# Attention inner loop: score and PV steps per key tile, three score banks and three ring banks, weighted interleaving of steps

A Trainium2 kernel in raw Bass, reviewed for correctness before it was run.

## The reference

~~~python
import numpy as np
import jax
import jax.numpy as jnp
def _softmax(x, axis=-1):
    return jax.nn.softmax(x, axis=axis)
def _gelu(x):
    return jax.nn.gelu(x, approximate=True)
def _silu(x):
    return jax.nn.silu(x)
def _sigmoid(x):
    return jax.nn.sigmoid(x)
def _layernorm(x, axis=-1, eps=1e-05):
    m = jnp.mean(x, axis=axis, keepdims=True)
    v = jnp.var(x, axis=axis, keepdims=True)
    return (x - m) / jnp.sqrt(v + eps)
def _scatter_add(tgt, idx, src, axis=0):
    return tgt.at[idx].add(src)
def _segment_sum(src, seg, n):
    return jax.ops.segment_sum(src, seg, n)
kernel_name = 'mk_adaln_d1_jaxref_r8_b6ec93'
def setup_inputs(seed: int=0):
    np.random.seed(seed)
    _w = jnp.asarray
    def _L0_attn_setup():
        import jax, jax.numpy as jnp
        import numpy as np
        EMB = 128
        NQ = 16
        NKV = 4
        D = 64
        B, S = (1, 256)
        ROPE_BASE = 10000.0
        def _rotary(t):
            d = t.shape[-1]
            inv_freq = 1.0 / ROPE_BASE ** (jnp.arange(0, d, 2, dtype=jnp.float32) / d)
            pos = jnp.arange(t.shape[1], dtype=jnp.float32)
            ang = pos[:, None] * inv_freq[None, :]
            cos = jnp.concatenate([jnp.cos(ang), jnp.cos(ang)], axis=-1)[None, :, None, :]
            sin = jnp.concatenate([jnp.sin(ang), jnp.sin(ang)], axis=-1)[None, :, None, :]
            x1, x2 = (t[..., :d // 2], t[..., d // 2:])
            t_rot = jnp.concatenate([-x2, x1], axis=-1)
            return t * cos + t_rot * sin
        key = jax.random.key(seed)
        ks = jax.random.split(key, 5)
        std = 0.02
        return {'x': jax.random.normal(ks[0], (B, S, EMB), jnp.float32), 'Wq': jax.random.normal(ks[1], (EMB, NQ * D), jnp.float32) * std, 'bq': jnp.zeros((NQ * D,), jnp.float32), 'Wk': jax.random.normal(ks[2], (EMB, NKV * D), jnp.float32) * std, 'bk': jnp.zeros((NKV * D,), jnp.float32), 'Wv': jax.random.normal(ks[3], (EMB, NKV * D), jnp.float32) * std, 'bv': jnp.zeros((NKV * D,), jnp.float32), 'Wo': jax.random.normal(ks[4], (NQ * D, EMB), jnp.float32) * std, 'bo': jnp.zeros((EMB,), jnp.float32)}
    _L0_attn_in = _L0_attn_setup()
    def _L0_ffn_setup():
        import jax, jax.numpy as jnp
        import numpy as np
        W_SCALE = 0.02
        TOP_K = 2
        key = jax.random.key(seed)
        ks = jax.random.split(key, 5)
        B, S, H, I, E = (2, 128, 128, 512, 8)
        return {'x': jax.random.normal(ks[0], (B, S, H), dtype=jnp.float32), 'gate': jax.random.normal(ks[1], (H, E), dtype=jnp.float32) * W_SCALE, 'experts_w1': jax.random.normal(ks[2], (E, H, I), dtype=jnp.float32) * W_SCALE, 'experts_w2': jax.random.normal(ks[3], (E, I, H), dtype=jnp.float32) * W_SCALE, 'experts_w3': jax.random.normal(ks[4], (E, H, I), dtype=jnp.float32) * W_SCALE}
    _L0_ffn_in = _L0_ffn_setup()
    _L0_c = _w((lambda *s: np.random.randn(*s).astype(np.float32) * 0.05)(1, 128))
    _L0_wmod = _w((lambda *s: np.random.randn(*s).astype(np.float32) * 0.05)(128, 6 * 128) * 128 ** (-0.5))
    _d = {'L0_attn_x': _L0_attn_in['x'], 'L0_attn_Wq': _L0_attn_in['Wq'], 'L0_attn_bq': _L0_attn_in['bq'], 'L0_attn_Wk': _L0_attn_in['Wk'], 'L0_attn_bk': _L0_attn_in['bk'], 'L0_attn_Wv': _L0_attn_in['Wv'], 'L0_attn_bv': _L0_attn_in['bv'], 'L0_attn_Wo': _L0_attn_in['Wo'], 'L0_attn_bo': _L0_attn_in['bo'], 'L0_ffn_gate': _L0_ffn_in['gate'], 'L0_ffn_experts_w1': _L0_ffn_in['experts_w1'], 'L0_ffn_experts_w2': _L0_ffn_in['experts_w2'], 'L0_ffn_experts_w3': _L0_ffn_in['experts_w3'], 'L0_c': _L0_c, 'L0_wmod': _L0_wmod}
    _x0 = _d['L0_attn_x']
    _d['L0_attn_x'] = jax.random.normal(jax.random.fold_in(jax.random.key(seed), 1), (1, 2048, 128), dtype=_x0.dtype)
    del _x0
    return _d
def reference(L0_attn_x, L0_attn_Wq, L0_attn_bq, L0_attn_Wk, L0_attn_bk, L0_attn_Wv, L0_attn_bv, L0_attn_Wo, L0_attn_bo, L0_ffn_gate, L0_ffn_experts_w1, L0_ffn_experts_w2, L0_ffn_experts_w3, L0_c, L0_wmod):
    def _L0_attn_ref(x, Wq, bq, Wk, bk, Wv, bv, Wo, bo):
        import jax, jax.numpy as jnp
        import numpy as np
        EMB = 128
        NQ = 16
        NKV = 4
        D = 64
        B, S = (1, 256)
        ROPE_BASE = 10000.0
        def _rotary(t):
            d = t.shape[-1]
            inv_freq = 1.0 / ROPE_BASE ** (jnp.arange(0, d, 2, dtype=jnp.float32) / d)
            pos = jnp.arange(t.shape[1], dtype=jnp.float32)
            ang = pos[:, None] * inv_freq[None, :]
            cos = jnp.concatenate([jnp.cos(ang), jnp.cos(ang)], axis=-1)[None, :, None, :]
            sin = jnp.concatenate([jnp.sin(ang), jnp.sin(ang)], axis=-1)[None, :, None, :]
            x1, x2 = (t[..., :d // 2], t[..., d // 2:])
            t_rot = jnp.concatenate([-x2, x1], axis=-1)
            return t * cos + t_rot * sin
        b, s, _ = x.shape
        g = NQ // NKV
        q = (x @ Wq + bq).reshape(b, s, NQ, D)
        k = (x @ Wk + bk).reshape(b, s, NKV, D)
        v = (x @ Wv + bv).reshape(b, s, NKV, D)
        q = _rotary(q)
        k = _rotary(k)
        qg = q.reshape(b, s, NKV, g, D)
        scale = 1.0 / jnp.sqrt(jnp.float32(D))
        logits = jnp.einsum('bqhgd,bkhd->bhgqk', qg, k) * scale
        causal = jnp.tril(jnp.ones((s, s), bool))
        logits = jnp.where(causal, logits, jnp.float32(-1e+30))
        w = jax.nn.softmax(logits, axis=-1)
        out = jnp.einsum('bhgqk,bkhd->bqhgd', w, v).reshape(b, s, NQ * D)
        return out @ Wo + bo
    def _L0_ffn_ref(x, gate, experts_w1, experts_w2, experts_w3):
        import jax, jax.numpy as jnp
        import numpy as np
        W_SCALE = 0.02
        TOP_K = 2
        E = experts_w1.shape[0]
        router_logits = jnp.einsum('bsh,he->bse', x, gate)
        routing_weights, selected = jax.lax.top_k(router_logits, TOP_K)
        routing_weights = jax.nn.softmax(routing_weights, axis=-1)
        onehot = jax.nn.one_hot(selected, E, dtype=x.dtype)
        tok_w = jnp.einsum('bsk,bske->bse', routing_weights, onehot)
        g = jnp.einsum('bsh,ehi->ebsi', x, experts_w1)
        u = jnp.einsum('bsh,ehi->ebsi', x, experts_w3)
        hid = jax.nn.silu(g) * u
        eo = jnp.einsum('ebsi,eih->ebsh', hid, experts_w2)
        out = jnp.einsum('ebsh,bse->bsh', eo, tok_w)
        return out
    x = L0_attn_x
    mod = (_silu(L0_c) @ L0_wmod).reshape(L0_c.shape[0], 6, 1, -1)
    sa, ca, ga, sb, cb, gb = (mod[:, 0], mod[:, 1], mod[:, 2], mod[:, 3], mod[:, 4], mod[:, 5])
    ga = (2 * (ga >= 0) - 1) * jnp.maximum(jnp.abs(ga), 0.25)
    gb = (2 * (gb >= 0) - 1) * jnp.maximum(jnp.abs(gb), 0.25)
    h = _layernorm(x, axis=-1) * (1 + ca) + sa
    x = x + ga * _L0_attn_ref(h, L0_attn_Wq, L0_attn_bq, L0_attn_Wk, L0_attn_bk, L0_attn_Wv, L0_attn_bv, L0_attn_Wo, L0_attn_bo)
    h = _layernorm(x, axis=-1) * (1 + cb) + sb
    x = x + gb * _L0_ffn_ref(h, L0_ffn_gate, L0_ffn_experts_w1, L0_ffn_experts_w2, L0_ffn_experts_w3)
    return x
_drawn_inputs = setup_inputs
def setup_inputs(seed=0):
    import zlib
    import numpy as np
    out = dict(_drawn_inputs(seed))
    spreads = {'L0_attn_bq': (0.0, 0.8),
     'L0_attn_bk': (0.0, 0.8),
     'L0_attn_bv': (0.0, 0.536),
     'L0_attn_bo': (0.0, 0.323)}
    factors = {'L0_attn_Wq': 8.0,
     'L0_attn_Wk': 8.0,
     'L0_attn_Wv': 8.0,
     'L0_attn_Wo': 3.813,
     'L0_ffn_gate': 8.0,
     'L0_ffn_experts_w1': 8.0,
     'L0_ffn_experts_w2': 8.0,
     'L0_ffn_experts_w3': 8.0}
    for name, (base, spread) in spreads.items():
        noise = np.random.default_rng([zlib.crc32(name.encode()), seed]).standard_normal(out[name].shape)
        drawn = base * np.exp(spread * noise) if base else spread * noise
        out[name] = jnp.asarray(drawn.astype(out[name].dtype))
    for name, factor in factors.items():
        out[name] = (out[name] * factor).astype(out[name].dtype)
    return out
~~~

## The kernel before

This version passed the check below.

Parts that the change does not touch are left out, as marked.

~~~python
from contextlib import ExitStack
import numpy as np
import concourse.bass as bass
from concourse import mybir
ALU = mybir.AluOpType
ACT = mybir.ActivationFunctionType
AX = mybir.AxisListType
F32 = mybir.dt.float32
F32R = mybir.dt.float32r
BF16 = mybir.dt.bfloat16
P = 128
BANK = 512
HEAD = 64
HALF = HEAD // 2
LN_EPS = 1e-5
GATE_FLOOR = 0.25
MASKED = -1e30
ROPE_BASE = 10000.0
def rotary_tables(tokens):
    inv_freq = (1.0 / np.float32(ROPE_BASE) ** (np.arange(0, HEAD, 2, dtype=np.float32) / np.float32(HEAD)))
    angle = np.arange(tokens, dtype=np.float32)[:, None] * inv_freq.astype(np.float32)[None, :]
    cos, sin = np.cos(angle).astype(np.float32), np.sin(angle).astype(np.float32)
    return cos, np.concatenate([-sin, sin], 1)
def constants(tokens, experts):
    cos, sin = rotary_tables(tokens)
    row, col = np.arange(P)[:, None], np.arange(P)[None, :]
    earlier = np.arange(experts)[None, :] < np.arange(experts)[:, None]
    return {
        "k_cos": cos,
        "k_sin": sin,
# ... lines 31 to 35 left out
def block_kernel(nc, x_in, Wq, bq, Wk, bk, Wv, bv, Wo, bo, gate, w1, w2, w3, c, wmod,
                 cos, sin, ident_in, causal_in, earlier_in, out):
    T, E = x_in.shape[1], x_in.shape[2]
    GROUPS = Wk.shape[1] // HEAD
    QH = Wq.shape[1] // HEAD // GROUPS
    PAIRS = QH // 2
    TILES = T // P
    QK = (QH + 1) * HEAD
    QKV = QK + HEAD
    NX, INNER = w1.shape[0], w1.shape[2]
    IT = INNER // P
    TB = BANK // P
    CHUNKS = TILES // TB
    SCALE = float(HEAD) ** -0.5
    assert E == P and SCALE == 0.125 and QH == 4
    PAIR_STEPS = range(CHUNKS * PAIRS)
    N_J = CHUNKS * PAIRS
    def spread(*lists):
        keyed = [(lo + (hi - lo) * (k + 0.5) / len(items), n, k, item)
                 for n, (items, lo, hi) in enumerate(lists) for k, item in enumerate(items)]
        return [item for *_, item in sorted(keyed, key=lambda x: x[:3])]
    def max_steps(J):
        ch = J % N_J // PAIRS
        steps = []
        for m in range(2):
            steps += [("max", J, m, t, b) for t in range(TB) for b in range(ch + 1)]
            steps.append(("qmax", J, m))
        return steps
    def prep_steps(ch):
        i = ch * TB
        return [("proj", i), ("proj", i + 1), ("low", i), ("proj", i + 2), ("low", i + 1), ("qk", i),
                ("proj", i + 3), ("low", i + 2), ("qk", i + 1), ("low", i + 3), ("qk", i + 2), ("qk", i + 3)]
    def tail_steps(J):
        steps = [("poolsum", J, m, J // PAIRS) for m in range(2)]
        steps += [("sum", J, m, piece) for m in range(2) for piece in range(3)]
        steps += [("rowsum", J), ("norm", J)]
        return steps + ([("out", J // PAIRS)] if J % PAIRS == PAIRS - 1 else [])
    next_maxima = [("qk", i) for i in range(TILES, TILES + TB)] + max_steps(N_J)
    i = TILES
    next_parts = [("proj", i), ("proj", i + 1), ("low", i), ("proj", i + 2), ("low", i + 1), ("proj", i + 3),
                  ("low", i + 2), ("low", i + 3)]
    lead_in = next_parts + next_maxima
    body = [("values",)]
    pending = []
    for J in PAIR_STEPS:
        ch = J // PAIRS
        main = []
        for q in range(ch + 1):
            for z in range(2):
                main += [("s", J, q, z, 0), ("s", J, q, z, 1)] + pending
                if z == 0 and q > 1:
                    main += [("poolsum", J, m, q - 1) for m in range(2)]
                pending = [("pv", J, q, z)]
        side = []
        if J > 0:
            side.append((tail_steps(J - 1), 0.0, 0.6))
        if J + 1 < N_J:
            side.append((max_steps(J + 1), 0.05, 1.0))
        if J % PAIRS == 0 and ch + 1 < CHUNKS:
            side.append((prep_steps(ch + 1), 0.0, 0.9))
        if J + 1 == N_J:
            side.append((next_parts, 0.2, 0.9))
        body += spread((main, 0.0, 1.0), *side)
    body += pending + spread((next_maxima, 0.0, 1.0), (tail_steps(N_J - 1), 0.1, 0.9))
    class Counts:
        def __init__(self, order):
# ... lines 102 to 107 left out
            self.number = number
            self.slot_at, self.engine_of = {}, []
            for x in order:
                for key, engine in {
# ... lines 112 to 114 left out
                }.get(x[0], []):
                    self.slot_at[key] = len(self.engine_of)
                    self.engine_of.append(engine)
            self.vector_links = sum((x[0] == "qmax" and x[1] % N_J >= PAIRS)
                                    + (x[0] == "sum" and x[1] >= PAIRS and x[3] == 1) + 2 * (x[0] == "rowsum")
                                    for x in order)
        def emptied(self, key):
            n = self.slot_at[key]
            return self.engine_of[n], self.engine_of[:n + 1].count(self.engine_of[n])
    QUADS = 7
    quad_of, quad_owner = {}, []
    for x in body:
        if x[0] == "s" and x[3] == 0:
            _, J, q, _, m = x
            if q < J // PAIRS or q == 0:
                quad_of[J, m, q] = len(quad_owner)
                quad_owner.append((J, m, q))
    with ExitStack() as ctx:
        def sb(name, shape, dt=F32):
            return ctx.enter_context(nc.sbuf_tensor(name, shape, dt))
        def sem(name):
            return ctx.enter_context(nc.semaphore(name))
        PS = ctx.enter_context(nc.psum_tensor("PS", [P, 8, BANK], F32))
        SCORES, RING, AV = 0, 4, 6
        ident = sb("ident", [P, P])
        ident16 = sb("ident16", [P, P], BF16)
        causal16 = sb("causal16", [P, 2, P], BF16)
        cos_sb = sb("cos_sb", [P, TILES, HALF])
        sin_sb = sb("sin_sb", [P, TILES, HEAD])
        wqkv = sb("wqkv", [P, GROUPS + 1, QKV])
        bqkv = sb("bqkv", [P, GROUPS + 1, QKV])
        wo_sb = sb("wo_sb", [P, GROUPS, PAIRS, E])
        c_sb = sb("c_sb", [P, 1])
# ... lines 148 to 151 left out
        XA = sb("XA", [P, TILES, E])
# ... lines 153 to 163 left out
        QT = sb("QT", [P, 2, QH, BANK], F32R)
        QMT = sb("QMT", [P, QH, BANK], F32R)
        KT = sb("KT", [P, 2, T], F32R)
        V = sb("V", [P, TILES, HEAD])
# ... lines 168 to 175 left out
        X = full[:, 0].rearrange("p a b -> p (a b)").rearrange("p (i e) -> p i e", e=E)
# ... lines 177 to 223 left out
        POOL_OPS = 4
        def loop_sems(n):
            k = n.number
            return [
                (proj_added, k.get("proj", 0)), (pool_chain, POOL_OPS * k.get("proj", 0)),
                (rotated_ready, k.get("proj", 0)), (pool_added, k.get("poolsum", 0)),
                (ring_filled, len(n.engine_of)), (ring_act, n.engine_of.count("act")),
                (ring_dve, n.engine_of.count("dve")), (vector_chain, n.vector_links),
                (max_ready, k.get("qmax", 0)), (scores_ready, k.get("s", 0)), (probs_ready, k.get("s", 0)),
                (pv_done, k.get("pv", 0)), (sum_ready, k.get("sum", 0) // 3),
                (attn_ready, k.get("norm", 0)), (values_ready, k.get("values", 0)),
                (parts_ready, k.get("low", 0)), (low_ready, k.get("low", 0)), (q_max_ready, k.get("low", 0)),
            ]
        ring_sem = {"act": ring_act, "dve": ring_dve}
        def ring_bank(n, width):
            return PS[:, RING + n % 2, 0:width]
        lead, loop = Counts(lead_in), Counts(body)
        UNITS = CHUNKS * IT
        @block.sync
        def _(sp):
            sp.dma_start(X[:], x_in[0].rearrange("(i p) e -> p i e", p=P)).then_inc(ld_x, 16)
            sp.dma_start(wmod_sb[:], wmod).then_inc(ld_mod, 16)
            sp.dma_start(c_sb[:], c.rearrange("a e -> e a")).then_inc(ld_mod, 16)
            sp.dma_start(ident[:], ident_in).then_inc(ld_const, 16)
            sp.dma_start(causal[:], causal_in).then_inc(ld_const, 16)
            sp.dma_start(bo_sb[:], bo.partition_broadcast(P)).then_inc(ld_const, 16)
            sp.dma_start(wo_sb[:], Wo.rearrange("(g j p) e -> p g j e", p=P, j=PAIRS)).then_inc(ld_const, 16)
            q_cols, k_cols = slice(0, QH * HEAD), slice(QH * HEAD, QK)
            for m, (w, b, at) in enumerate(((Wq, bq, q_cols), (Wk, bk, k_cols), (Wv, bv, slice(QK, QKV)))):
                w_g, b_g = w.rearrange("e (g n) -> e g n", g=GROUPS), b.rearrange("(g n) -> g n", g=GROUPS)
                for lo, n in ((0, GROUPS), (GROUPS, 1)):
                    sp.dma_start(wqkv[:, lo:lo + n, at], w_g[:, 0:n]).then_inc(ld_attn, 16)
                    sp.dma_start(bqkv[:, lo:lo + n, at], b_g[0:n].partition_broadcast(P)).then_inc(ld_attn, 16)
            sp.dma_start(cos_sb[:], cos.rearrange("(i p) d -> p i d", p=P)).then_inc(ld_attn, 16)
            sp.dma_start(sin_sb[:], sin.rearrange("(i p) d -> p i d", p=P)).then_inc(ld_attn, 16)
# ... lines 259 to 264 left out
            def end_walk(n):
                for s, count in loop_sems(n):
                    if count:
                        sp.wait_ge(s, count)
                sp.wait_ge(engine_through, 4)
                for s, count in loop_sems(n):
# ... lines 271 to 275 left out
            with sp.Fori(0, GROUPS) as g:
                end_walk(loop)
            sp.dma_start(full[:, 5, 2, 0:NX * NX], earlier_in).then_inc(ld_router, 16)
            for b in range(2):
                load_expert(b, b)
# ... lines 281 to 289 left out
        def _(pool):
# ... lines 291 to 302 left out
            for r in range(1, TB):
                last = nc.gpsimd.memset(diag[:, :, r, 0:r * P], 0.0)
            last.then_inc(pads_ready, 1)
            pool.wait_ge(ld_attn, 240)
            def walk(n, ends):
                chain[0] = 0
                for x in n.order:
                    if x[0] == "proj":
                        rotary(n, x)
                    elif x[0] == "poolsum":
                        _, J, m, q = x
                        ch = J // PAIRS
                        if q > 1:
                            pool.wait_ge(pool_added, n.at["poolsum", J, m, q - 1] + 1)
                        if q < ch:
                            pool.wait_ge(pv_done, n.at["pv", J, q, 1] + 1)
                            a, b = quad_of[J, m, q] % QUADS, quad_of[J, m, q - 1] % QUADS
                            nc.gpsimd.tensor_tensor(full[:, a], full[:, a], full[:, b], ALU.add)\
                              .then_inc(pool_added, 1)
                            continue
                        pool.wait_ge(probs_ready, n.at["s", J, ch, 1, m] + 1)
                        acc = full[:, quad_of[J, m, max(ch - 1, 0)] % QUADS]
                        if ch:
                            pool.wait_ge(pv_done, n.at["pv", J, ch - 1, 1] + 1)
                            for r in range(TB):
                                last = nc.gpsimd.tensor_tensor(acc[:, r, r * P:BANK], acc[:, r, r * P:BANK],
                                                               diag[:, m, r, r * P:BANK], ALU.add)
                        else:
                            for r in range(0, TB, 2):
                                last = nc.gpsimd.tensor_tensor(acc[:, r // 2, r * P:BANK], diag[:, m, r, r * P:BANK],
                                                               diag[:, m, r + 1, r * P:BANK], ALU.add)
                        last.then_inc(pool_added, 1)
                pool.sem_inc(engine_through, 1)
                pool.wait_ge(group_go, ends)
            def rotary(n, x):
                i = x[1] % TILES
                pool.wait_ge(proj_added, n.at[x] + 1)
                if n.at[x] >= 2:
                    pool.wait_ge(low_ready, n.at[x] - 1)
                    pool.wait_ge(q_max_ready, n.at[x] - 1)
                qk = qkv_sb[:, i % 2, :].rearrange("p (h n) -> p h n", n=HEAD)
                rc = rot_cos[:].rearrange("p (h n) -> p h n", n=HEAD)
                rs = rot_sin[:].rearrange("p (h n) -> p h n", n=HEAD)
# ... lines 346 to 350 left out
                for lo, hi in ((0, HALF), (HALF, HEAD)):
                    sn = sin_sb[:, i:i + 1, lo:hi].broadcast_to([P, QH + 1, HALF])
                    done = link(nc.gpsimd.tensor_tensor(rs[:, :, lo:hi], qk[:, :, HALF - lo:HEAD - lo], sn, ALU.mult))
                pool.wait_ge(pool_chain, done)
                done = link(nc.gpsimd.tensor_tensor(ro, rc, rs, ALU.add))
                assert chain[0] == POOL_OPS * (n.at[x] + 1)
                pool.wait_ge(pool_chain, done)
                pool.sem_inc(rotated_ready, 1)
            walk(lead, 1)
            with pool.Fori(0, GROUPS) as g:
                walk(loop, g + 2)
            def gate_w2(b):
                nc.gpsimd.tensor_tensor(w2_gated[:, b], w2_sb[:, b],
                                        gates[:, 1:2, :].broadcast_to([P, IT, E]), ALU.mult).then_inc(w2_ready, 1)
            pool.wait_ge(mod_ready, 1)
            for b in range(2):
                pool.wait_ge(ld_w[b], 48)
                gate_w2(b)
            with pool.Fori(0, NX // 2 - 1) as turn:
                e0 = turn * 2
                for b in range(2):
                    pool.wait_ge(ld_w[b], e0 * 24 + 96)
                    pool.wait_ge(y_filled, (e0 + b + 1) * CHUNKS)
                    gate_w2(b)
        @block.scalar
        def _(act):
            act.wait_ge(ld_mod, 32)
            nc.scalar.activation(silu_c[:], c_sb[:, 0:1].broadcast_to([P, P]), ACT.Silu).then_inc(silu_c_ready, 1)
            def norm(k):
                act.wait_ge(var_ready, k + 1)
                nc.scalar.activation(rstd[:], moments[:, :, 1], ACT.Sqrt).then_inc(std_ready, 1)
                if k == 0:
                    act.wait_ge(mod_ready, 1)
                for r in range(CHUNKS):
                    act.wait_ge(norm_transposed, k * CHUNKS + r + 1)
                    nc.scalar.activation(hT[:, r * TB:(r + 1) * TB, :].rearrange("p a b -> p (a b)"), PS[:, r, :],
                                         ACT.Identity, bias=modcol[:, 2 * k:2 * k + 1],
                                         scale=modcol[:, 2 * k + 1:2 * k + 2]).then_inc(hT_ready, 1)
            norm(0)
            def ring_to(n, dst, key, width, shape=None):
                slot = n.slot_at[key]
                act.wait_ge(ring_filled, slot + 1)
                src = PS[:, RING + slot % 2, 0:width]
                if shape:
                    src = src.rearrange("p (a b) -> p a b", a=shape)
                nc.scalar.activation(dst, src, ACT.Copy).then_inc(ring_act, 1)
            def exps(n, x):
                _, J, q, z, m = x
                ch = J // PAIRS
                b = SCORES + 2 * (n.at[x] % 2)
                if q < ch:
                    k = quad_of[J, m, q]
                    if z == 0 and k >= QUADS:
                        oJ, om, oq = quad_owner[k - QUADS]
                        if oq >= oJ // PAIRS - 1:
                            act.wait_ge(ring_filled, n.slot_at["rowsum", oJ] + 1)
                        else:
                            act.wait_ge(pool_added, n.at["poolsum", oJ, om, oq + 1] + 1)
                    act.wait_ge(scores_ready, n.at[x] + 1)
                    nc.scalar.activation(full[:, k % QUADS, 2 * z:2 * z + 2, :].rearrange("p a b -> p (a b)"),
                                         PS[:, b:b + 2, :].rearrange("p a b -> p (a b)"), ACT.Exp)\
                      .then_inc(probs_ready, 1)
                else:
                    if z == 0 and J > 0:
                        act.wait_ge(pv_done, n.at["pv", J - 1, (J - 1) // PAIRS, 1] + 1)
                        act.wait_ge(pool_added, n.at["poolsum", J - 1, m, (J - 1) // PAIRS] + 1)
                    act.wait_ge(scores_ready, n.at[x] + 1)
                    for r in (2 * z, 2 * z + 1):
                        last = nc.scalar.activation(diag[:, m, r, r * P:BANK], PS[:, b + r % 2, r * P:BANK], ACT.Exp)
                    last.then_inc(probs_ready, 1)
            def round_parts(n, x):
                b, ch = x[1] % TB, x[1] // TB
                act.wait_ge(rotated_ready, n.at[x] + 1)
                if ("k", x[1] - TB) in n.slot_at:
                    act.wait_ge(ring_filled, n.slot_at["k", x[1] - TB] + 1)
                q = rotated[:, b % 2, 0:QH * HEAD].rearrange("p (h n) -> p h n", n=HEAD)
                k = rotated[:, b % 2, QH * HEAD:QK].unsqueeze(1).broadcast_to([P, 2, HEAD])
                nc.scalar.copy(q_split[:, b, :, 0, :], q)
                nc.scalar.copy(k_split[:, b, 0, :].rearrange("p (a n) -> p a n", a=2), k).then_inc(parts_ready, 1)
                nc.scalar.copy(q_max[:, ch % 2, b, :, 0:HEAD], q).then_inc(q_max_ready, 1)
            def walk(n, ends):
                for x in n.order:
                    if x[0] == "low":
                        round_parts(n, x)
                    elif x[0] == "qk":
                        i = x[1] % TILES
                        ch, t = divmod(i, TB)
                        ring_to(n, QT[:, ch % 2, :, t * P:(t + 1) * P], ("q",) + x[1:], QH * P, QH)
                        ring_to(n, KT[:, :, i * P:(i + 1) * P], ("k",) + x[1:], 2 * P, 2)
                    elif x[0] == "qmax":
                        ring_to(n, QMT[:, 2 * (x[1] % PAIRS) + x[2], :], x, BANK)
                    elif x[0] == "s":
                        exps(n, x)
                    elif x[0] == "values":
                        nc.scalar.copy(V[:, 0:TB, :], V_next[:]).then_inc(values_ready, 1)
                act.sem_inc(engine_through, 1)
                act.wait_ge(group_go, ends)
            act.wait_ge(pads_ready, 1)
            walk(lead, 1)
            with act.Fori(0, GROUPS) as g:
                walk(loop, g + 2)
            norm(1)
            act.wait_ge(logits_ready, 1)
            nc.scalar.activation(tok_w[:], logits[:], ACT.Exp).then_inc(exp_logits, 1)
            with act.Fori(0, NX // 2) as turn:
                e0 = turn * 2
                for u in range(2 * UNITS):
                    act.wait_ge(gu_filled, e0 * UNITS + u + 1)
                    nc.scalar.activation(silu_g[:, u % 2, :], PS[:, 2 * (u % 2), :], ACT.Silu).then_inc(silu_ready, 1)
        @block.vector
        def _(dve):
            chain = [0]
            def link(ins):
                chain[0] += 1
                ins.then_inc(dve_chain, 1)
                dve.wait_ge(dve_chain, chain[0])
            def norm(k, source):
                for i in range(TILES):
                    last = nc.vector.bn_stats(stats[:, i, :], source[:, i, :])
# ... lines 470 to 503 left out
            dve.sem_inc(mod_ready, 1)
            norm(0, X)
            dve.wait_ge(ld_attn, 240)
            nc.vector.tensor_scalar(wqkv[:, :, 0:QH * HEAD], wqkv[:, :, 0:QH * HEAD], SCALE, None, ALU.mult)
            nc.vector.tensor_scalar(bqkv[:, :, 0:QH * HEAD], bqkv[:, :, 0:QH * HEAD], SCALE, None, ALU.mult)\
              .then_inc(q_scaled, 1)
            dve.wait_ge(q_scaled, 1)
            vlinks = [0]
            def vlink(ins):
                vlinks[0] += 1
                ins.then_inc(vector_chain, 1)
                dve.wait_ge(vector_chain, vlinks[0])
            def step(n, x, g):
                def ring_wait(key):
                    dve.wait_ge(ring_filled, n.slot_at[key] + 1)
                    return RING + n.slot_at[key] % 2
                kind = x[0]
                if kind == "proj":
                    i = x[1]
                    bank = ring_wait(x)
                    if n.at[x] >= 2:
                        dve.wait_ge(rotated_ready, n.at[x] - 1)
                    nc.vector.tensor_tensor(qkv_sb[:, i % 2, :], PS[:, bank, 0:QK],
                                            bqkv[:, bass.ds(g, 1), 0:QK].rearrange("p o n -> p (o n)"), ALU.add)\
                      .then_inc(proj_added, 1)
                    v = V[:, i, :] if i < TILES else V_next[:, i - TILES, :]
                    nc.vector.tensor_tensor(v, PS[:, bank, QK:QKV],
                                            bqkv[:, bass.ds(g, 1), QK:QKV].rearrange("p o n -> p (o n)"), ALU.add)\
                      .then_inc(ring_dve, 1)
                elif kind == "low":
                    b = x[1] % TB
                    dve.wait_ge(parts_ready, n.at[x] + 1)
# ... lines 536 to 540 left out
                elif kind == "max":
                    _, J, m, t, b = x
                    ch = J % N_J // PAIRS
                    bank = ring_wait(x)
                    width = BANK if b < ch else (t + 1) * P
                    if ch == 0:
                        nc.vector.tensor_reduce(q_max[:, 0, t, 2 * (J % PAIRS) + m, HEAD:HEAD + 1],
                                                PS[:, bank, 0:width], AX.X, ALU.max, negate=True).then_inc(ring_dve, 1)
                    else:
                        nc.vector.reduce_max(part_max[:, t, b:b + 1], PS[:, bank, 0:width], AX.X).then_inc(ring_dve, 1)
                elif kind == "qmax":
                    _, J, m = x
                    ch = J % N_J // PAIRS
                    dve.wait_ge(ring_dve, n.emptied(("max", J, m, TB - 1, ch))[1])
                    if ch:
                        vlink(nc.vector.tensor_reduce(q_max[:, ch % 2, :, 2 * (J % PAIRS) + m, HEAD],
                                                      part_max[:, :, 0:ch + 1], AX.X, ALU.max, negate=True))
                    dve.sem_inc(max_ready, 1)
                elif kind == "sum":
# ... lines 560 to 562 left out
                    if piece == 0:
                        dve.wait_ge(pool_added, n.at["poolsum", J, m, ch] + 1)
                    if ch == 0:
                        if piece == 2:
                            nc.vector.tensor_tensor(acc[:, 0, 2 * P:BANK], acc[:, 0, 2 * P:BANK],
                                                    acc[:, 1, 2 * P:BANK], ALU.add).then_inc(sum_ready, 1)
                    elif piece < 2:
                        ins = nc.vector.tensor_tensor(acc[:, piece], acc[:, piece], acc[:, piece + 2], ALU.add)
                        if piece == 1:
                            vlink(ins)
                    else:
                        nc.vector.tensor_tensor(acc[:, 0], acc[:, 0], acc[:, 1], ALU.add).then_inc(sum_ready, 1)
                elif kind == "rowsum":
                    J = x[1]
                    bank = ring_wait(x)
                    nc.vector.transpose(sum_cols[:], PS[:, bank, :]).then_inc(ring_dve, 1)
                    dve.wait_ge(ring_dve, n.emptied(x)[1])
                    vlink(nc.vector.reciprocal(inv_cols[:], sum_cols[:, 0:BANK:32]))
                    vlink(nc.vector.transpose(inv_rows[:].rearrange("p (a b) -> p a b", b=32),
                                              inv_cols[:].unsqueeze(2).broadcast_to([P, BANK // 32, 32])))
                elif kind == "norm":
                    J = x[1]
                    dve.wait_ge(pv_done, n.at["pv", J, J // PAIRS, 1] + 1)
                    nc.vector.tensor_tensor(attnT[:, J % PAIRS, :], PS[:, AV + J % 2, :], inv_rows[:], ALU.mult)\
                      .then_inc(attn_ready, 1)
                elif kind == "out":
                    bank = ring_wait(x)
                    ch = x[1]
                    rows = XA[:, ch * TB:(ch + 1) * TB, :].rearrange("p a b -> p (a b)")
                    nc.vector.tensor_tensor(rows, rows, PS[:, bank, :], ALU.add).then_inc(ring_dve, 1)
            dve.wait_ge(pads_ready, 1)
            def walk(n, g, ends):
                vlinks[0] = 0
                for x in n.order:
                    step(n, x, g + 1 if x[0] == "proj" and x[1] >= TILES else g)
                dve.sem_inc(engine_through, 1)
                dve.wait_ge(group_go, ends)
            walk(lead, -1, 1)
            with dve.Fori(0, GROUPS) as g:
                walk(loop, g, g + 2)
            norm(1, XA)
            dve.wait_ge(router_filled, 1)
            dve.wait_ge(ld_router, 16)
# ... lines 606 to 653 left out
        def _(pe):
# ... lines 655 to 659 left out
            for n, m in enumerate((0, 1, 3, 4)):
                last = nc.tensor.matmul(PS[:, 6, n:n + 1], wmod_sb[:, m * E:(m + 1) * E], silu_c[:, 0:1],
                                        start=True, stop=True)
            last.then_inc(mod_filled, 1)
            def norm(k):
                if k == 0:
                    pe.wait_ge(ld_const, 64)
                for r in range(CHUNKS):
                    pe.wait_ge(norm_ready, k * CHUNKS + r + 1)
                    for t in range(TB):
                        last = nc.tensor.transpose(PS[:, r, t * P:(t + 1) * P], X[:, r * TB + t, :], ident[:])
                    last.then_inc(norm_transposed, 1)
            norm(0)
            pe.wait_ge(ld_attn, 240)
            pe.wait_ge(hT_ready, CHUNKS)
            known = {}
            def need(s, value):
                if known.get(id(s), 0) < value:
                    known[id(s)] = value
                    pe.wait_ge(s, value)
            def step(n, x, g):
                def ring_bank(key):
                    k = n.slot_at[key]
                    if k >= 2:
                        engine = n.engine_of[k - 2]
                        need(ring_sem[engine], n.engine_of[:k - 1].count(engine))
                    return RING + k % 2
                def taken(key):
                    if key in n.slot_at:
                        engine, count = n.emptied(key)
                        need(ring_sem[engine], count)
                kind = x[0]
                if kind == "proj":
                    nc.tensor.matmul(PS[:, ring_bank(x), 0:QKV], hT[:, x[1] % TILES, :],
                                     wqkv[:, bass.ds(g, 1), :].rearrange("p o n -> p (o n)"),
                                     start=True, stop=True).then_inc(ring_filled, 1)
                elif kind == "qk":
                    i = x[1]
                    need(low_ready, n.at["low", i] + 1)
                    bank = ring_bank(("q", i))
                    for h in range(QH):
                        last = nc.tensor.transpose(PS[:, bank, h * P:(h + 1) * P],
                                                   q_split[:, i % TB, h].rearrange("p a b -> p (a b)").bitcast(F32),
                                                   ident[:])
                    last.then_inc(ring_filled, 1)
                    bank = ring_bank(("k", i))
                    for m in range(2):
                        last = nc.tensor.transpose(PS[:, bank, m * P:(m + 1) * P], k_split[:, i % TB, m].bitcast(F32),
                                                   ident[:])
                    last.then_inc(ring_filled, 1)
                elif kind == "max":
                    _, J, m, t, b = x
                    taken(("k", J // PAIRS * TB + t))
                    ch, h = J % N_J // PAIRS, 2 * (J % PAIRS) + m
                    bank = ring_bank(x)
                    last_bank = b == ch
                    w = (t + 1) * P if last_bank else BANK
                    last = nc.tensor.matmul(PS[:, bank, 0:w], QT[:, ch % 2, h, t * P:(t + 1) * P],
                                            KT[:, 0, b * BANK:b * BANK + w], start=True, stop=not last_bank)
                    if last_bank:
                        last = nc.tensor.matmul(PS[:, bank, w - P:w], ident16[:], causal16[:, 0, :],
                                                start=False, stop=True)
                    last.then_inc(ring_filled, 1)
                elif kind == "qmax":
                    _, J, m = x
                    need(max_ready, n.at[x] + 1)
                    if ("low", J // PAIRS * TB + TB - 1) in n.at:
                        need(q_max_ready, n.at["low", J // PAIRS * TB + TB - 1] + 1)
                    bank = ring_bank(x)
                    for t in range(TB):
                        last = nc.tensor.transpose(PS[:, bank, t * P:(t + 1) * P],
                                                   q_max[:, J // PAIRS % 2, t, 2 * (J % PAIRS) + m, :].bitcast(F32),
                                                   ident[:])
                    last.then_inc(ring_filled, 1)
                elif kind == "s":
                    _, J, q, z, m = x
                    ch, h, k = J // PAIRS, 2 * (J % PAIRS) + m, n.at[x]
                    taken(("k", ch * TB + TB - 1))
                    taken(("qmax", J, m))
                    if k >= 2:
                        need(probs_ready, k - 1)
                    for r in (2 * z, 2 * z + 1):
                        kt = q * TB + r
                        q0 = r * P if q == ch else 0
                        o = PS[:, SCORES + 2 * (k % 2) + r % 2, q0:BANK]
                        nc.tensor.matmul(o, KT[:, 0, kt * P:(kt + 1) * P], QT[:, ch % 2, h, q0:BANK],
                                         start=True, stop=False)
                        last = nc.tensor.matmul(o, KT[:, 1, kt * P:(kt + 1) * P], QMT[:, h, q0:BANK],
                                                start=False, stop=q < ch)
                        if q == ch:
                            last = nc.tensor.matmul(PS[:, SCORES + 2 * (k % 2) + r % 2, q0:q0 + P], ident16[:],
                                                    causal16[:, 1, :], start=False, stop=True)
                    last.then_inc(scores_ready, 1)
                elif kind == "pv":
                    _, J, q, z = x
                    ch = J // PAIRS
                    need(probs_ready, n.at["s", J, q, z, 1] + 1)
                    need(values_ready, 1)
                    if q == 0 and z == 0 and J >= 2:
                        need(attn_ready, J - 1)
                    for r in (2 * z, 2 * z + 1):
                        kt = q * TB + r
                        q0 = r * P if q == ch else 0
                        for m in range(2):
                            pT = full[:, quad_of[J, m, q] % QUADS, r, :] if q < ch else diag[:, m, r, q0:BANK]
                            last = nc.tensor.matmul(PS[HEAD * m:HEAD * (m + 1), AV + J % 2, q0:BANK], V[:, kt, :],
                                                    pT, start=(kt == 0), stop=(kt == ch * TB + TB - 1))
                    last.then_inc(pv_done, 1)
                elif kind == "rowsum":
                    J = x[1]
                    need(sum_ready, 2 * J + 2)
                    bank = ring_bank(x)
                    for m in range(2):
                        acc = full[:, quad_of[J, m, max(J // PAIRS - 1, 0)] % QUADS, 0, :]
                        last = nc.tensor.matmul(PS[HEAD * m:HEAD * (m + 1), bank, :], ones[:], acc,
                                                start=True, stop=True)
                    last.then_inc(ring_filled, 1)
                elif kind == "out":
                    ch = x[1]
                    need(attn_ready, PAIRS * (ch + 1))
                    bank = ring_bank(x)
                    for t in range(TB):
                        for j in range(PAIRS):
                            last = nc.tensor.matmul(PS[:, bank, t * P:(t + 1) * P], attnT[:, j, t * P:(t + 1) * P],
                                                    wo_sb[:, bass.ds(g, 1), j, :].rearrange("p o n -> p (o n)"),
                                                    start=(j == 0), stop=(j == PAIRS - 1))
# ... lines 786 to 835 left out
_INS = ["L0_attn_x", "L0_attn_Wq", "L0_attn_bq", "L0_attn_Wk", "L0_attn_bk", "L0_attn_Wv", "L0_attn_bv",
        "L0_attn_Wo", "L0_attn_bo", "L0_ffn_gate", "L0_ffn_experts_w1", "L0_ffn_experts_w2",
        "L0_ffn_experts_w3", "L0_c", "L0_wmod"]
_OUTS = [((1, 2048, 128), "float32")]
def kernel(**inputs):
# ... lines 841 to 848 left out
    for name, a in laid.items():
        arrays[f"in_{name}_dram"] = a
        args.append(nc.dram_tensor(f"in_{name}_dram", a.shape, _mybir.dt.from_np(a.dtype), kind="ExternalInput").ap())
    for i, (shape, dtype) in enumerate(_OUTS):
        dt = _mybir.dt.from_np(_np.dtype(dtype))
        args.append(nc.dram_tensor(f"out_{i}_dram", shape, dt, kind="ExternalOutput").ap())
# ... lines 855 to 858 left out
~~~

## The change

The score, exp and PV steps now handle one 128-key tile each instead of two. PSUM is re-divided into three single-bank score buffers, three ring buffers and the two attention accumulators, so TensorE can run further ahead of ScalarE and VectorE. The static interleaving places each step by an estimated cost rather than by its count, so that side work spreads evenly along the main stream. Semaphore counts still come from the same step lists.

~~~diff
--- before.py
+++ after.py
@@ -44,16 +44,28 @@
     QKV = QK + HEAD
     NX, INNER = w1.shape[0], w1.shape[2]
     IT = INNER // P
     TB = BANK // P
+    SCORE_BANKS, RING_BANKS = 3, 3
     CHUNKS = TILES // TB
     SCALE = float(HEAD) ** -0.5
     assert E == P and SCALE == 0.125 and QH == 4
     PAIR_STEPS = range(CHUNKS * PAIRS)
     N_J = CHUNKS * PAIRS
+    def weight(x):
+        if x[0] in ("s", "max"):
+            _, J, m, t, b = x if x[0] == "max" else (x[0], x[1], x[4], x[3], x[2])
+            part = 1.0 if b < J % N_J // PAIRS else ((t + 1) if x[0] == "max" else (TB - t)) / TB
+            return part * (2.8 if x[0] == "max" else 2.0)
+        return {"pv": 2.1, "qmax": 2.0, "proj": 3.0, "low": 3.0, "qk": 3.5, "poolsum": 0.5, "sum": 2.8,
+                "rowsum": 7.0, "norm": 2.8, "out": 8.0}[x[0]]
     def spread(*lists):
-        keyed = [(lo + (hi - lo) * (k + 0.5) / len(items), n, k, item)
-                 for n, (items, lo, hi) in enumerate(lists) for k, item in enumerate(items)]
+        keyed = []
+        for n, (items, lo, hi) in enumerate(lists):
+            total, before = sum(map(weight, items)), 0.0
+            for k, item in enumerate(items):
+                keyed.append((lo + (hi - lo) * (before + weight(item) / 2) / total, n, k, item))
+                before += weight(item)
         return [item for *_, item in sorted(keyed, key=lambda x: x[:3])]
     def max_steps(J):
         ch = J % N_J // PAIRS
         steps = []
@@ -80,13 +92,13 @@
     for J in PAIR_STEPS:
         ch = J // PAIRS
         main = []
         for q in range(ch + 1):
-            for z in range(2):
-                main += [("s", J, q, z, 0), ("s", J, q, z, 1)] + pending
-                if z == 0 and q > 1:
+            for r in range(TB):
+                main += [("s", J, q, r, 0), ("s", J, q, r, 1)] + pending
+                if r == 0 and q > 1:
                     main += [("poolsum", J, m, q - 1) for m in range(2)]
-                pending = [("pv", J, q, z)]
+                pending = [("pv", J, q, r)]
         side = []
         if J > 0:
             side.append((tail_steps(J - 1), 0.0, 0.6))
         if J + 1 < N_J:
@@ -134,9 +146,9 @@
             return ctx.enter_context(nc.sbuf_tensor(name, shape, dt))
         def sem(name):
             return ctx.enter_context(nc.semaphore(name))
         PS = ctx.enter_context(nc.psum_tensor("PS", [P, 8, BANK], F32))
-        SCORES, RING, AV = 0, 4, 6
+        SCORES, RING, AV = 0, 3, 6
         ident = sb("ident", [P, P])
         ident16 = sb("ident16", [P, P], BF16)
         causal16 = sb("causal16", [P, 2, P], BF16)
         cos_sb = sb("cos_sb", [P, TILES, HALF])
@@ -234,10 +246,8 @@
                 (attn_ready, k.get("norm", 0)), (values_ready, k.get("values", 0)),
                 (parts_ready, k.get("low", 0)), (low_ready, k.get("low", 0)), (q_max_ready, k.get("low", 0)),
             ]
         ring_sem = {"act": ring_act, "dve": ring_dve}
-        def ring_bank(n, width):
-            return PS[:, RING + n % 2, 0:width]
         lead, loop = Counts(lead_in), Counts(body)
         UNITS = CHUNKS * IT
         @block.sync
         def _(sp):
@@ -314,17 +324,17 @@
                         ch = J // PAIRS
                         if q > 1:
                             pool.wait_ge(pool_added, n.at["poolsum", J, m, q - 1] + 1)
                         if q < ch:
-                            pool.wait_ge(pv_done, n.at["pv", J, q, 1] + 1)
+                            pool.wait_ge(pv_done, n.at["pv", J, q, TB - 1] + 1)
                             a, b = quad_of[J, m, q] % QUADS, quad_of[J, m, q - 1] % QUADS
                             nc.gpsimd.tensor_tensor(full[:, a], full[:, a], full[:, b], ALU.add)\
                               .then_inc(pool_added, 1)
                             continue
-                        pool.wait_ge(probs_ready, n.at["s", J, ch, 1, m] + 1)
+                        pool.wait_ge(probs_ready, n.at["s", J, ch, TB - 1, m] + 1)
                         acc = full[:, quad_of[J, m, max(ch - 1, 0)] % QUADS]
                         if ch:
-                            pool.wait_ge(pv_done, n.at["pv", J, ch - 1, 1] + 1)
+                            pool.wait_ge(pv_done, n.at["pv", J, ch - 1, TB - 1] + 1)
                             for r in range(TB):
                                 last = nc.gpsimd.tensor_tensor(acc[:, r, r * P:BANK], acc[:, r, r * P:BANK],
                                                                diag[:, m, r, r * P:BANK], ALU.add)
                         else:
@@ -389,36 +399,33 @@
             norm(0)
             def ring_to(n, dst, key, width, shape=None):
                 slot = n.slot_at[key]
                 act.wait_ge(ring_filled, slot + 1)
-                src = PS[:, RING + slot % 2, 0:width]
+                src = PS[:, RING + slot % RING_BANKS, 0:width]
                 if shape:
                     src = src.rearrange("p (a b) -> p a b", a=shape)
                 nc.scalar.activation(dst, src, ACT.Copy).then_inc(ring_act, 1)
             def exps(n, x):
-                _, J, q, z, m = x
+                _, J, q, r, m = x
                 ch = J // PAIRS
-                b = SCORES + 2 * (n.at[x] % 2)
+                bank = SCORES + n.at[x] % SCORE_BANKS
                 if q < ch:
                     k = quad_of[J, m, q]
-                    if z == 0 and k >= QUADS:
+                    if r == 0 and k >= QUADS:
                         oJ, om, oq = quad_owner[k - QUADS]
                         if oq >= oJ // PAIRS - 1:
                             act.wait_ge(ring_filled, n.slot_at["rowsum", oJ] + 1)
                         else:
                             act.wait_ge(pool_added, n.at["poolsum", oJ, om, oq + 1] + 1)
                     act.wait_ge(scores_ready, n.at[x] + 1)
-                    nc.scalar.activation(full[:, k % QUADS, 2 * z:2 * z + 2, :].rearrange("p a b -> p (a b)"),
-                                         PS[:, b:b + 2, :].rearrange("p a b -> p (a b)"), ACT.Exp)\
-                      .then_inc(probs_ready, 1)
+                    nc.scalar.activation(full[:, k % QUADS, r, :], PS[:, bank, :], ACT.Exp).then_inc(probs_ready, 1)
                 else:
-                    if z == 0 and J > 0:
-                        act.wait_ge(pv_done, n.at["pv", J - 1, (J - 1) // PAIRS, 1] + 1)
+                    if r == 0 and J > 0:
+                        act.wait_ge(pv_done, n.at["pv", J - 1, (J - 1) // PAIRS, TB - 1] + 1)
                         act.wait_ge(pool_added, n.at["poolsum", J - 1, m, (J - 1) // PAIRS] + 1)
                     act.wait_ge(scores_ready, n.at[x] + 1)
-                    for r in (2 * z, 2 * z + 1):
-                        last = nc.scalar.activation(diag[:, m, r, r * P:BANK], PS[:, b + r % 2, r * P:BANK], ACT.Exp)
-                    last.then_inc(probs_ready, 1)
+                    nc.scalar.activation(diag[:, m, r, r * P:BANK], PS[:, bank, r * P:BANK], ACT.Exp)\
+                      .then_inc(probs_ready, 1)
             def round_parts(n, x):
                 b, ch = x[1] % TB, x[1] // TB
                 act.wait_ge(rotated_ready, n.at[x] + 1)
                 if ("k", x[1] - TB) in n.slot_at:
@@ -515,9 +522,9 @@
                 dve.wait_ge(vector_chain, vlinks[0])
             def step(n, x, g):
                 def ring_wait(key):
                     dve.wait_ge(ring_filled, n.slot_at[key] + 1)
-                    return RING + n.slot_at[key] % 2
+                    return RING + n.slot_at[key] % RING_BANKS
                 kind = x[0]
                 if kind == "proj":
                     i = x[1]
                     bank = ring_wait(x)
@@ -581,9 +588,9 @@
                     vlink(nc.vector.transpose(inv_rows[:].rearrange("p (a b) -> p a b", b=32),
                                               inv_cols[:].unsqueeze(2).broadcast_to([P, BANK // 32, 32])))
                 elif kind == "norm":
                     J = x[1]
-                    dve.wait_ge(pv_done, n.at["pv", J, J // PAIRS, 1] + 1)
+                    dve.wait_ge(pv_done, n.at["pv", J, J // PAIRS, TB - 1] + 1)
                     nc.vector.tensor_tensor(attnT[:, J % PAIRS, :], PS[:, AV + J % 2, :], inv_rows[:], ALU.mult)\
                       .then_inc(attn_ready, 1)
                 elif kind == "out":
                     bank = ring_wait(x)
@@ -679,12 +686,12 @@
                     pe.wait_ge(s, value)
             def step(n, x, g):
                 def ring_bank(key):
                     k = n.slot_at[key]
-                    if k >= 2:
-                        engine = n.engine_of[k - 2]
-                        need(ring_sem[engine], n.engine_of[:k - 1].count(engine))
-                    return RING + k % 2
+                    if k >= RING_BANKS:
+                        engine = n.engine_of[k - RING_BANKS]
+                        need(ring_sem[engine], n.engine_of[:k - RING_BANKS + 1].count(engine))
+                    return RING + k % RING_BANKS
                 def taken(key):
                     if key in n.slot_at:
                         engine, count = n.emptied(key)
                         need(ring_sem[engine], count)
@@ -731,40 +738,39 @@
                                                    q_max[:, J // PAIRS % 2, t, 2 * (J % PAIRS) + m, :].bitcast(F32),
                                                    ident[:])
                     last.then_inc(ring_filled, 1)
                 elif kind == "s":
-                    _, J, q, z, m = x
+                    _, J, q, r, m = x
                     ch, h, k = J // PAIRS, 2 * (J % PAIRS) + m, n.at[x]
                     taken(("k", ch * TB + TB - 1))
                     taken(("qmax", J, m))
-                    if k >= 2:
-                        need(probs_ready, k - 1)
-                    for r in (2 * z, 2 * z + 1):
-                        kt = q * TB + r
-                        q0 = r * P if q == ch else 0
-                        o = PS[:, SCORES + 2 * (k % 2) + r % 2, q0:BANK]
-                        nc.tensor.matmul(o, KT[:, 0, kt * P:(kt + 1) * P], QT[:, ch % 2, h, q0:BANK],
-                                         start=True, stop=False)
-                        last = nc.tensor.matmul(o, KT[:, 1, kt * P:(kt + 1) * P], QMT[:, h, q0:BANK],
-                                                start=False, stop=q < ch)
-                        if q == ch:
-                            last = nc.tensor.matmul(PS[:, SCORES + 2 * (k % 2) + r % 2, q0:q0 + P], ident16[:],
-                                                    causal16[:, 1, :], start=False, stop=True)
+                    if k >= SCORE_BANKS:
+                        need(probs_ready, k - SCORE_BANKS + 1)
+                    kt = q * TB + r
+                    q0 = r * P if q == ch else 0
+                    bank = SCORES + k % SCORE_BANKS
+                    o = PS[:, bank, q0:BANK]
+                    nc.tensor.matmul(o, KT[:, 0, kt * P:(kt + 1) * P], QT[:, ch % 2, h, q0:BANK],
+                                     start=True, stop=False)
+                    last = nc.tensor.matmul(o, KT[:, 1, kt * P:(kt + 1) * P], QMT[:, h, q0:BANK],
+                                            start=False, stop=q < ch)
+                    if q == ch:
+                        last = nc.tensor.matmul(PS[:, bank, q0:q0 + P], ident16[:], causal16[:, 1, :],
+                                                start=False, stop=True)
                     last.then_inc(scores_ready, 1)
                 elif kind == "pv":
-                    _, J, q, z = x
+                    _, J, q, r = x
                     ch = J // PAIRS
-                    need(probs_ready, n.at["s", J, q, z, 1] + 1)
+                    need(probs_ready, n.at["s", J, q, r, 1] + 1)
                     need(values_ready, 1)
-                    if q == 0 and z == 0 and J >= 2:
+                    if q == 0 and r == 0 and J >= 2:
                         need(attn_ready, J - 1)
-                    for r in (2 * z, 2 * z + 1):
-                        kt = q * TB + r
-                        q0 = r * P if q == ch else 0
-                        for m in range(2):
-                            pT = full[:, quad_of[J, m, q] % QUADS, r, :] if q < ch else diag[:, m, r, q0:BANK]
-                            last = nc.tensor.matmul(PS[HEAD * m:HEAD * (m + 1), AV + J % 2, q0:BANK], V[:, kt, :],
-                                                    pT, start=(kt == 0), stop=(kt == ch * TB + TB - 1))
+                    kt = q * TB + r
+                    q0 = r * P if q == ch else 0
+                    for m in range(2):
+                        pT = full[:, quad_of[J, m, q] % QUADS, r, :] if q < ch else diag[:, m, r, q0:BANK]
+                        last = nc.tensor.matmul(PS[HEAD * m:HEAD * (m + 1), AV + J % 2, q0:BANK], V[:, kt, :],
+                                                pT, start=(kt == 0), stop=(kt == ch * TB + TB - 1))
                     last.then_inc(pv_done, 1)
                 elif kind == "rowsum":
                     J = x[1]
                     need(sum_ready, 2 * J + 2)
~~~

## The check

The check is the build for the chip, then a run in the instruction-level simulator with its race detector on. The run must end, and the outputs must be finite and agree with the reference within bounds. The ways it can end:

A. it passes
B. a data race: two accesses to the same memory (SBUF, PSUM or DRAM) that nothing orders, a PSUM bank conflict among them
C. a semaphore race: a wait that different increments can meet, or an increment or clear that is not ordered with a wait and can change what the wait sees
D. deadlock or hang: instructions wait on each other for ever, whether the build finds the cycle, the simulator stops, or the run times out
E. NaN or inf turns up in an output or on the way
F. wrong values: finite, but they differ from the reference by more than the check allows
G. a read of memory that was never written or still holds another tile's data, or an access out of bounds
H. the build refuses the kernel: no space, an operand or instruction that the hardware rules do not allow, or a check of the builder such as low-precision accumulation
I. the chip stops the program with an error

## The review, before the run

**PSUM map.** Scores use banks 0–2 (`SCORES + k % SCORE_BANKS`), the ring uses 3–5 (`RING = 3`, `% RING_BANKS`), and AV uses 6–7. PE, ACT and DVE all use the same moduli, so nothing overlaps.

Bank 3 has moved from scores to ring, and `norm` also writes banks 0–3.
- Before the lead, `pe.wait_ge(hT_ready, CHUNKS)` covers ACT's reads.
- After the loop, `end_walk` waits for the full `ring_act` and `ring_dve` counts before `group_go`.

**Score bank reuse.** Step k needs `probs_ready >= k - 2`, which means exps 0..k-3 are done. Exp k-3 is the last reader of that bank. ACT reads `SCORES + n.at[x] % SCORE_BANKS` after `scores_ready >= at + 1`. Each step opens with `start=True` in its own bank, so no other group's written-bits are cleared.

**Ring reuse.** Slot k waits on the engine of slot k-3, with count `engine_of[:k - 2]`, which includes k-3. `ring_filled` counts slots in PE order, and "qk" takes its two slots in list order.

**Counts.** `s` rises to 160 and `pv` to 80 per trip. Each step makes one increment, and `loop_sems` reads the totals from the order, so `end_walk` and its clears still match.

**Indices.** `quad_of` tests `x[3] == 0`, which now means r == 0: still one quad per (J, m, q). Every old `z = 1` end-of-block reference became `TB - 1`: poolsum (three), the diag wait and norm. PV order in AV is unchanged, with `start=(kt == 0)` per half.

**Buffers reused in flight.**
- `diag`: the r == 0 wait covers `pv_done` of J-1 and its poolsum for the same m. Later r follow in ACT order.
- `full`: the r == 0 wait covers the whole quad. For ch ≥ 1 Pool overwrites a quad only after `pv(J, q, TB - 1)`.
- AV: `need(attn_ready, J - 1)` stays at q = r = 0.
- QT, KT, QMT: ACT rewrites them after the exps that consumed the earlier scores.

**Deadlock, the least trusted place.** The weights move steps, so every wait should point backwards in the common order. Order inside each list holds because all weights are positive. The cross-list waits need numbers.
- Quad 21, s(6,2,0,1), waits for rowsum(5). Main totals 93.6, so s sits at 51.8/93.6 = 0.553. The tail totals 35.6, so rowsum sits at 21.3/35.6·0.6 = 0.359. Backward.
- Quad 27, s(7,2,0,1) at 0.553, waits for rowsum(6) at 21.3/27.6·0.6 = 0.463. Backward. Other reused quads wait on an earlier J.
- norm(J-1) sits after the pending pv: for J = 1, 0.570 against 0.274.
- One wait points forward. In J = 1, ACT at s(1,0,0,0) (0.054) waits for pv(0,0,3) (0.274).
  - PE's steps between them are s(1,0,0,1) and max(2,0,t,b).
  - s(1,0,0,1) has k = 9 and needs `probs_ready >= 7`; J = 0 already gives 8.
  - The max slots are emptied by DVE. The last ACT slot, qmax(1,1), precedes s(1,0,0,0).
  - DVE's sums in the window need poolsum(0,m,0) at 0.005 and 0.016, which depend only on J = 0.
  - PE therefore reaches the pv and ACT is released.

**V tiles.** pv has no direct wait on DVE's V write. The proj of a chunk runs in an earlier pair period, and many later ring slots force PE past that `ring_dve` count, so depth 3 does not open a gap. Chunk 0 uses `values_ready`.

**Weights.** The tuple swap for "s" gives J, m, r, q correctly. Every kind passed to `spread` has an entry; "values" never enters it.

**PSUM collisions.** The Trainium skill's PSUM page says two engines in one bank and quadrant collide even at different columns. Every handover here is by whole bank.

**Numerics and build.** Arithmetic and summation order are the same. The exp now reads one bank. The deleted outer `ring_bank` has no visible user; a use in a part not shown would fail at build.

Chances: A 89, B 3, C 1, D 3, E 0.5, F 1.5, G 0.5, H 1, I 0.5.

Forecast: A

## The result

The version passed the check.

## Which parts matter

Each of these was run through the same check:

- the change without its part at lines 318 to 326 (from `pool.wait_ge(pv_done, n.at["pv", J, q, 1] + 1)`) of the kernel before: failed with a data race ("RaceCondition: Single-core race (core 0) / READ(diag) without proper synchronization with prior op WRITE(diag) which is Activation instruction #46, but this READ is only synchronized with Activation instructions through #40. / Prior Instruction I-642 : ACT Activation wait:S[scores_ready]>=5 out=[dt.float32@diag_set+1280:[[4096, 128], [1, 256]]] in=[dt.float32@PS_set+768:[[4096, 128], [1, 256]], 0, 1, 0] func=ActivationFunctionType.Exp  update:S[probs_ready]++1")
- the change without its part at lines 393 to 420 (from `src = PS[:, RING + slot % 2, 0:width]`) of the kernel before: was refused by the build ("IndexError: index 4 for dimension 2 is out of range [0, 4) for [128, 2, 4, 512]. Note bass does not support negative indexing. /   line 385, in block_kernel: @block.scalar /   line 461, in _: walk(loop, g + 2)")
- the change without its part at lines 683 to 766 (from `if k >= 2:`) of the kernel before: was refused by the build ("AssertionError: Matmult input 0 (QT) has a count below 1 in its access pattern [[4096, 128], [1, 0]] ([step, count] per dimension): it is an empty slice. Skip the instruction when the slice is empty (on trn2 a count of 0 can hang the engine's next instruction) /   line 660, in block_kernel: @block.tensor /   line 804, in _: walk(loop, g, g + 2)")

## Why

**Diag and the last tile of a block.** Pool sums the diag tiles that ACT writes one step at a time. The wait is now `pool.wait_ge(probs_ready, n.at["s", J, ch, TB - 1, m] + 1)`, so all four tiles are written first.

The run without the Pool part decides that this is needed. The old key `("s", J, ch, 1, m)` still exists, because 1 is now a valid tile number. The build accepts it and the wait comes too early.

The reported write is at `diag_set+1280` with 256 columns, behind `scores_ready>=5`. That is m = 0, r = 2 (2·512 + 2·128), score index 4, in bank 4 % 3 = 1 (`PS_set+768` = 512 + 256). For s(0,0,·,0) the old wait asks for `probs_ready` 3, while r = 2 and r = 3 need 5 and 7.

The `norm` wait on `("pv", J, J // PAIRS, TB - 1)` has the same form. Leaving it at 1 would weaken that guard, but in this order DVE first waits in `rowsum` for a ring slot that PE fills after that PV, so a race need not follow (not run).

**Score banks.** Step k waits for `need(probs_ready, k - SCORE_BANKS + 1)`, that is exps 0 to k-3. Exp k-3 is the last reader of bank k % 3. A bound one lower would let PE overwrite a bank that ACT may still read (not run).

**Ring banks.** PE uses `RING + k % RING_BANKS` and counts `n.engine_of[:k - RING_BANKS + 1]`, which includes slot k-3. ACT and DVE use the same modulus. With `% 2` left in DVE's `ring_wait`, slot 2 would be read from bank 3 while PE filled bank 5 (not run).

**Tile index.** The runs without the ACT part and without the PE part were refused by the build. A tile number of 2 read as a pair number gives r = 4: index 4 of a dimension of 4 on ACT, and q0 = 512, an empty slice of `QT`, on PE. Both refusals come before any simulation, so they say nothing of the bank or count lines in the same parts.

**Order of steps.** The weights are positive, so each list keeps its own order. Across lists:
- Quad 21 waits for rowsum(5), placed at 0.359 against 0.553.
- Quad 27 waits for rowsum(6), placed at 0.463 against 0.553.
- In J = 1, s(1,0,0,0) comes before pv(0,0,3) in code order, and ACT at the former waits for PE at the latter. PE still gets there: s(1,0,0,1) is index 9 and needs `probs_ready` 7, and J = 0 gives 8.

**V.** For chunk c ≥ 1, proj runs in pair period 2c-2 and qmax(2c, m) in 2c-1. DVE raises `max_ready` only after a `ring_dve` wait whose count includes those proj writes. PE takes `need(max_ready, n.at[x] + 1)` before it reaches pv(2c, c, ·).

**Counts.** `loop_sems` takes its totals from the order: 160 for `s` and 80 for `pv` per trip.

**Not settled.** No run leaves out the weights, the DVE lines or the move of `RING` to bank 3 alone. Those rest on the full pass and on reading. Whether the new order is faster was not measured.

## On a chip

The check compares values and ordering in a simulator, so the gain from three-deep banks and one exp per tile is open; the Trainium skill's VectorE page gives each ScalarE instruction from PSUM to SBUF a fixed cost besides its per-element cost, and most exps are now half as long. Its PSUM page says that a same-bank, same-quadrant overlap of two engines raises an error and can spoil data; the code hands banks over by semaphore, but no chip run is shown.

## The review in hindsight

The forecast was right. Three steps decided it. It matched the three-deep waits to the moduli on all engines. It listed every old end-of-block key ("Every old `z = 1` end-of-block reference became `TB - 1`"). It computed positions for several waits that cross lists, and found a forward wait in J = 1 with its numbers.

The Pool key got only one clause, yet a run shows that its old form builds and then races on diag. It deserved numbers as much as the deadlock did.

The V paragraph is the weak spot. "many later ring slots force PE past that `ring_dve` count" names no slot. The code gives a firmer chain: `dve.wait_ge(ring_dve, ...)` before `dve.sem_inc(max_ready, 1)`, and PE's `need(max_ready, n.at[x] + 1)` in the earlier pair period. The line on QT, KT and QMT likewise states ACT's order without working it through.

## What to carry to other kernels

When a step is split into finer ones, look at every wait that names the old last sub-step: its key may still exist and now mean an early one, which can build cleanly and race, as the Pool run shows. A stale index that left its range was caught by the build in the ACT and PE runs; one that stays in range may not be. When a buffer's depth changes, check the modulus on every engine and the reuse wait together.
